# A change to a kernel

A Trainium2 kernel in raw Bass. Each change is traced through the code before it is run; then its result is given, and at the end why.

## The inputs

From the reference program:

~~~python
kernel_name = 'mk_hybrid_d1_jaxref_r8_a91dd8'
~~~

The reference program's inputs, by name, type and shape:

~~~text
L0_attn_a_hidden_states: float32 [8, 512, 128]
L0_attn_a_W_q: float32 [128, 128]
L0_attn_b_ln1_g: float32 [128]
L0_attn_b_ln1_b: float32 [128]
L0_attn_b_ln2_g: float32 [128]
L0_attn_b_ln2_b: float32 [128]
L0_attn_b_time_decay: float32 [128]
L0_attn_b_time_first: float32 [128]
L0_attn_b_time_mix_k: float32 [128]
L0_attn_b_time_mix_v: float32 [128]
L0_attn_b_time_mix_r: float32 [128]
L0_attn_b_att_Wk: float32 [128, 128]
L0_attn_b_att_Wv: float32 [128, 128]
L0_attn_b_att_Wr: float32 [128, 128]
L0_attn_b_att_Wo: float32 [128, 128]
L0_attn_b_cm_k: float32 [128]
L0_attn_b_cm_r: float32 [128]
L0_attn_b_ffn_Wk: float32 [512, 128]
L0_attn_b_ffn_Wr: float32 [128, 128]
L0_attn_b_ffn_Wv: float32 [128, 512]
L0_ffn_router_w: float32 [8, 128]
L0_ffn_router_b: float32 [8]
L0_ffn_w1: float32 [8, 128, 512]
L0_ffn_b1: float32 [8, 512]
L0_ffn_w2: float32 [8, 512, 128]
L0_ffn_b2: float32 [8, 128]
L0_ffn_gamma: float32 [128]
L0_ffn_beta: float32 [128]
~~~

## The kernel

This version passes the check below. Parts that the changes do not touch are left out, as marked.

~~~python
from contextlib import ExitStack
import concourse.bass as bass
from concourse import mybir
from concourse.alu_op_type import AluOpType as ALU
F32 = mybir.dt.float32
ACT = mybir.ActivationFunctionType
P = 128
EPS = 1e-5
MIN_LOG = -1e38
STAGES = 4
QUIET_UNTIL = 2
WARM_UP = 16
DMA = 16
VECTORS = ["ln1_g", "ln1_b", "ln2_g", "ln2_b", "decay", "first", "mix_k", "mix_v", "mix_r", "cm_k", "cm_r", "b2"]
class At:
    def __init__(self, values, offset, active=True, quiet=False):
        self.values, self.offset, self.active, self.quiet = values, offset, active, quiet
        self.done, self.before = values[1][offset + 1], values[1][offset]
        self.looped = not isinstance(self.before, int)
        self.later = self.looped or self.before > 0
        self.first = not self.later
    def count(self, more=0, each=1):
        return self.values[each][self.offset + more]
    def freed(self, users):
        return users[:1] if self.looped else [(s, n) for s, n in users if n > 0]
def step(program):
    def run(b, *args, **more):
        if b.active:
            program(b, *args, **more)
    return run
def hybrid_layer(nc, hidden, w_q, w1, w2, b1, wk, wv, wr, wo, f_wk, f_wr, f_wv, vectors, gamma, beta, out):
    B, T, C = hidden.shape
    J = T // P
    H = w1.shape[1] // P
    assert C == P and f_wk.shape[1] == H * P
    with ExitStack() as ctx:
        def sb(name, shape):
            return ctx.enter_context(nc.sbuf_tensor(name, shape, F32))
        def sem(name):
            return ctx.enter_context(nc.semaphore(name))
        def rows(name):
            return sb(name, [P, J, P])
        def cols(name):
            return sb(name, [P, T])
# ... lines 45 to 51 left out
        VEC = sb("VEC", [P, len(VECTORS)])
        GAMMA = sb("GAMMA", [P, C])
        BETA = sb("BETA", [P, J, C])
        IDENT = sb("IDENT", [P, P])
        ONE = sb("ONE", [P, 1])
        WDEC = sb("WDEC", [P, 1])
        WEXP = sb("WEXP", [P, 1])
        WROW = sb("WROW", [P, T])
        MEAN = sb("MEAN", [P, P])
# ... lines 61 to 63 left out
        K_EPS, K_NEG, K_RSQRT = (sb(n, [P, 2 * J]) for n in ("K_EPS", "K_NEG", "K_RSQRT"))
        def vec(name):
            n = VECTORS.index(name)
            return VEC[:, n:n + 1]
        banks = [ctx.enter_context(nc.psum_tensor(f"bank{n}", [P, T], F32)) for n in range(8)]
# ... lines 69 to 81 left out
        class Norm:
            def __init__(self, n, kind="plain"):
                self.stats = sb(n + "_stats", [P, J, 6])
                self.mv = sb(n + "_mv", [P, J, 2])
                self.ve = sb(n + "_ve", [P, 2 * J])
                self.tmp = sb(n + "_tmp", [P, J])
                self.carry = sb(n + "_carry", [P, 1])
                self.nm = sb(n + "_nm", [P, J])
                self.rs = sb(n + "_rs", [P, 2 * J])
                self.nb = sb(n + "_nb", [P, J])
                self.back = sb(n + "_back", [P, J])
                self.stats_done = sem(n + "_stats_done")
                self.mv_ready = sem(n + "_mv_ready")
                self.ve_ready = sem(n + "_ve_ready")
                self.rs_ready = sem(n + "_rs_ready")
                if kind != "scale only":
                    self.nb_ready = sem(n + "_nb_ready")
                if kind == "twice":
                    self.tmp_ready = sem(n + "_tmp_ready")
                    self.q_ready = sem(n + "_q_ready")
        class Ffn:
            def __init__(self, n, x, x_ready, y_out, out_used, banks):
                self.bank_T, self.bank_h, self.bank_z = banks["T"], banks["h"], banks["z"]
                self.z_rows = self.bank_z[:].rearrange("p (j c) -> p j c", j=J)
                self.x, self.x_ready = x, x_ready
                self.norm, self.znorm = Norm(n + "_y"), Norm(n + "_z", "scale only")
                self.xb, self.xb_ready = rows(n + "_xb"), sem(n + "_xb_ready")
                self.y, self.y_ready = rows(n + "_y"), sem(n + "_y_ready")
                self.yT_psum = sem(n + "_yT_psum")
                self.yTb, self.yTb_ready = cols(n + "_yTb"), sem(n + "_yTb_ready")
                self.h = sb(n + "_h", [P, H, T])
                self.h_psum = [sem(f"{n}_h{f}_psum") for f in range(H)]
                self.h_ready = [sem(f"{n}_h{f}_ready") for f in range(H)]
                self.z_psum = sem(n + "_z_psum")
                self.zg, self.zg_ready = rows(n + "_zg"), sem(n + "_zg_ready")
                self.out, self.out_ready = y_out, sem(n + "_out_ready")
                self.out_used = out_used
        X0, x0_loaded = rows("X0"), sem("x0_loaded")
        na = Norm("attn")
        XN, xn_ready = rows("XN"), sem("xn_ready")
        xnT_psum, xnT_ready = sem("xnT_psum"), sem("xnT_ready")
        XNT = cols("XNT")
        GRAM, gram_psum, gram_ready = sb("GRAM", [P, C]), sem("gram_psum"), sem("gram_ready")
        PROJ, proj_psum, proj_ready = sb("PROJ", [P, C]), sem("proj_psum"), sem("proj_ready")
        attn_psum = sem("attn_psum")
        X1, x1_ready = rows("X1"), sem("x1_ready")
        X2, X3, X4 = rows("X2"), rows("X3"), rows("X4")
        x2_kept = sem("x2_kept")
        stored = sem("stored")
        nt = Norm("tmix", "twice")
        X2K = rows("X2K")
        back_half, back_ready = sem("back_half"), sem("back_ready")
        N, n_ready = rows("N"), sem("n_ready")
        nT_psum = sem("nT_psum")
        XA, xa_ready = sb("XA", [P, T + 1]), sem("xa_ready")
# ... lines 137 to 159 left out
        o_psum = sem("o_psum")
        U1, u1_ready = rows("U1"), sem("u1_ready")
        X2U, x2u_ready = rows("X2U"), sem("x2u_ready")
        ncm = Norm("cmix")
        NC, nc_ready = rows("NC"), sem("nc_ready")
        ncT_psum = sem("ncT_psum")
        XC, xc_ready = sb("XC", [P, T + 1]), sem("xc_ready")
# ... lines 167 to 169 left out
        kk_psum = [sem(f"kk{f}_psum") for f in range(H)]
        KR, kr_ready = sb("KR", [P, H, T]), [sem(f"kr{f}_ready") for f in range(H)]
        KK, kk_ready = sb("KK", [P, H, T]), [sem(f"kk{f}_ready") for f in range(H)]
        kv_psum, r2_psum = sem("kv_psum"), sem("r2_psum")
# ... lines 174 to 180 left out
        f1 = Ffn("f1", X1, x1_ready, X2, [(x2_kept, DMA), (n_ready, 1)], f1_banks)
        f2 = Ffn("f2", X3, x3_ready, X4, [(stored, DMA)], f2_banks)
        x2_ready, x4_ready = f1.out_ready, f2.out_ready
        def each_iteration(engines, body, after_first=None, dma_counts=()):
            first, last = STAGES, B
# ... lines 186 to 189 left out
            def numbers(i):
                return {each: {k: max(0, min(i + k, B)) * each for k in span} for each in (1, DMA)}
# ... lines 192 to 196 left out
                def held(value, name):
                    register = engines.alloc_register(name)
                    engines.reg_mov(register, value)
                    return engines.snap(register)
# ... lines 201 to 211 left out
            def load_x0(b):
                if b.later:
                    sp.wait_ge(x1_ready, b.before)
                sp.dma_start(X0[:], of(x0_dram, b)).then_inc(x0_loaded, DMA)
            @step
            def keep_x2(b):
                sp.wait_ge(x2_ready, b.done)
                if b.later:
                    sp.wait_ge(x2u_ready, b.before)
                sp.dma_start(X2K[:], X2[:]).then_inc(x2_kept, DMA)
            @step
            def store(b):
                sp.wait_ge(x4_ready, b.done)
                sp.dma_start(of(out_dram, b), X4[:]).then_inc(stored, DMA)
            def of(dram, b):
                return dram[bass.ds(b.count() * T, T), :].rearrange("(j p) c -> p j c", p=P)
            def iteration(s0, s1, s2, s3):
                load_x0(s0)
                keep_x2(s2)
                store(s3)
# ... lines 232 to 247 left out
        def _(pool):
            pool.memset(K_EPS[:], EPS).then_inc(const_ready, 1)
            pool.memset(K_NEG[:], -1.0).then_inc(const_ready, 1)
            pool.memset(K_RSQRT[:], -0.5).then_inc(const_ready, 1)
            pool.memset(ONE[:], 1.0).then_inc(const_ready, 1)
            pool.memset(MEAN[:], 1.0 / C).then_inc(const_ready, 1)
# ... lines 254 to 261 left out
            @step
            def scale(b, n, users, with_bias=True):
                pool.wait_ge(n.mv_ready, b.done)
                for s in users:
                    if b.later:
                        pool.wait_ge(s, b.before)
                pool.tensor_tensor(n.ve[:, 0:J], n.mv[:, :, 1], K_EPS[:, 0:J], ALU.add).then_inc(n.ve_ready, 1)
                if with_bias:
                    pool.tensor_tensor(n.nm[:], n.mv[:, :, 0], K_NEG[:, 0:J], ALU.mult)
                pool.wait_ge(n.ve_ready, b.done)
                pool.tensor_tensor(n.rs[:, 0:J], n.ve[:, 0:J], K_RSQRT[:, 0:J], ALU.pow).then_inc(n.rs_ready, 1)
                if with_bias:
                    pool.wait_ge(n.rs_ready, b.done)
                    pool.tensor_tensor(n.nb[:], n.nm[:], n.rs[:, 0:J], ALU.mult).then_inc(n.nb_ready, 1)
            @step
            def scale_twice(b, n):
                pool.wait_ge(n.mv_ready, b.done)
                if b.later:
                    pool.wait_ge(back_ready, b.before)
                if b.later:
                    pool.wait_ge(n_ready, b.before)
                pool.tensor_tensor(n.ve[:, J:], n.mv[:, :, 1], K_EPS[:, 0:J], ALU.add).then_inc(n.ve_ready, 1)
                pool.tensor_tensor(n.nm[:], n.mv[:, :, 0], K_NEG[:, 0:J], ALU.mult)
                pool.wait_ge(n.ve_ready, b.done)
                pool.tensor_tensor(n.tmp[:], n.ve[:, J:], K_EPS[:, 0:J], ALU.mult).then_inc(n.tmp_ready, 1)
                pool.wait_ge(n.tmp_ready, b.done)
                pool.tensor_tensor(n.ve[:, 0:J], n.mv[:, :, 1], n.tmp[:], ALU.add).then_inc(n.q_ready, 1)
                pool.wait_ge(n.q_ready, b.done)
                pool.tensor_tensor(n.rs[:], n.ve[:], K_RSQRT[:], ALU.pow).then_inc(n.rs_ready, 1)
                pool.wait_ge(n.rs_ready, b.done)
                pool.tensor_tensor(n.nb[:], n.nm[:], n.rs[:, 0:J], ALU.mult).then_inc(n.nb_ready, 1)
            @step
            def back_scale(b, n):
                pool.wait_ge(n.rs_ready, b.done)
                if b.later:
                    pool.wait_ge(u1_ready, b.before)
                pool.tensor_tensor(n.tmp[:], n.ve[:, 0:J], n.rs[:, 0:J], ALU.mult).then_inc(back_half, 1)
                pool.wait_ge(back_half, b.done)
                pool.tensor_tensor(n.back[:], n.tmp[:], n.rs[:, J:], ALU.mult).then_inc(back_ready, 1)
            def iteration(s0, s1, s2, s3):
                scale(s0, na, [xn_ready])
                scale(s1, f1.znorm, [f1.out_ready], with_bias=False)
                scale(s2, ncm, [nc_ready])
                scale_twice(s1, nt)
                scale(s3, f2.znorm, [f2.out_ready], with_bias=False)
                back_scale(s1, nt)
                scale(s0, f1.norm, [f1.y_ready])
                scale(s2, f2.norm, [f2.y_ready])
            each_iteration(pool, iteration)
        @block.vector
        def _(dve):
            v = nc.vector
            @step
            def stats(b, n, src, src_ready, each=1):
                dve.wait_ge(src_ready, b.count(1, each))
                if b.later:
                    dve.wait_ge(n.mv_ready, b.before)
                for j in range(J):
                    last = v.bn_stats(n.stats[:, j, :], src[:, j, :])
                last.then_inc(n.stats_done, 1)
            @step
            def mean_var(b, n, scale_ready):
                if b.later:
                    dve.wait_ge(scale_ready, b.before)
                dve.wait_ge(n.stats_done, b.done)
                v.memset(n.carry[:], 0.0)
                for j in range(J):
                    last = v.bn_aggr(n.mv[:, j, :], n.stats[:, j, :])
                last.then_inc(n.mv_ready, 1)
            @step
            def attn_out(b):
                dve.wait_ge(attn_psum, b.done)
                if b.later:
                    dve.wait_ge(f1.y_ready, b.before)
                if b.later:
                    dve.wait_ge(f1.xb_ready, b.before)
                v.tensor_tensor(X1[:], bank_aA[:].rearrange("p (j c) -> p j c", j=J), X0[:], ALU.add).then_inc(x1_ready, 1)
            @step
            def ffn_residual(b, f):
                if b.first:
                    dve.wait_ge(loaded["ffn"], 5 * DMA)
                dve.wait_ge(f.x_ready, b.done)
                if b.later:
                    dve.wait_ge(f.out_ready, b.before)
                v.tensor_tensor(f.xb[:], f.x[:], BETA[:], ALU.add).then_inc(f.xb_ready, 1)
            @step
            def ffn_gain(b, f):
                if b.first:
                    dve.wait_ge(loaded["ffn"], 5 * DMA)
                dve.wait_ge(f.z_psum, b.done)
                if b.later:
                    dve.wait_ge(f.out_ready, b.before)
                v.tensor_tensor(f.zg[:], f.z_rows, GAMMA[:].unsqueeze(1).broadcast_to([P, J, C]), ALU.mult).then_inc(f.zg_ready, 1)
            @step
            def ffn_out(b, f):
                dve.wait_ge(f.znorm.rs_ready, b.done)
                dve.wait_ge(f.zg_ready, b.done)
                dve.wait_ge(f.xb_ready, b.done)
                for s, each in f.out_used:
                    if b.later:
                        dve.wait_ge(s, b.count(0, each))
                for j in range(J):
                    last = v.scalar_tensor_tensor(f.out[:, j, :], f.zg[:, j, :], f.znorm.rs[:, j:j + 1], f.xb[:, j, :],
                                                  ALU.mult, ALU.add)
                last.then_inc(f.out_ready, 1)
            @step
            def change(b, x, x_ready, diff, diff_ready, diff_used):
                dve.wait_ge(x_ready, b.done)
                for s in diff_used:
                    if b.later:
                        dve.wait_ge(s, b.before)
                v.tensor_tensor(diff[:], x[:, 1:], x[:, 0:T], ALU.subtract).then_inc(diff_ready, 1)
            @step
            def mix(b, x, diff, diff_ready, weight, dst, dst_ready, dst_used):
                dve.wait_ge(diff_ready, b.done)
                if b.later:
                    dve.wait_ge(dst_used, b.before)
                v.scalar_tensor_tensor(dst[:], diff[:], vec(weight), x[:, 0:T], ALU.mult, ALU.add).then_inc(dst_ready, 1)
            @step
            def running_max(b):
                dve.wait_ge(k_psum, b.done)
                if b.later:
                    dve.wait_ge(diff_ready, b.before)
                v.tensor_tensor_scan(PP[:, 1:], WROW[:], bank_k[:], MIN_LOG, ALU.add, ALU.max).then_inc(pp_ready, 1)
            @step
            def differences(b):
# ... lines 388 to 390 left out
                if b.later:
                    dve.wait_ge(high_ready, b.before)
                v.scalar_tensor_tensor(DIFF[:, 0, :], PP[:, 0:T], WDEC[:], bank_k[:], ALU.add, ALU.subtract)
                v.scalar_tensor_tensor(DIFF[:, 1, :], bank_k[:], vec("first"), PP[:, 0:T],
                                       ALU.add, ALU.subtract).then_inc(diff_ready, 1)
            @step
            def exponents_low(b):
                dve.wait_ge(diff_ready, b.done)
                if b.later:
                    dve.wait_ge(ea_ready, b.before)
                v.tensor_scalar(LOW[:], DIFF[:], 0.0, None, ALU.min).then_inc(low_ready, 1)
            @step
            def exponents_high(b):
                dve.wait_ge(diff_ready, b.done)
                if b.later:
                    dve.wait_ge(eb_ready, b.before)
                v.tensor_scalar(HIGH[:], DIFF[:], 0.0, None, ALU.max).then_inc(high_ready, 1)
            @step
            def new_values(b):
                dve.wait_ge(eb_ready, b.done)
                dve.wait_ge(v_psum, b.done)
                if b.later:
                    dve.wait_ge(ab_ready, b.before)
                v.tensor_tensor(EV[:], EB[:, 0, :], bank_v[:], ALU.mult).then_inc(ev_ready, 1)
            @step
            def first_values(b):
                dve.wait_ge(ea_ready, b.done)
                dve.wait_ge(v_psum, b.done)
                if b.later:
                    dve.wait_ge(nd_ready, b.before)
                v.tensor_tensor(EA[:, 1, :], EA[:, 2, :], bank_v[:], ALU.mult).then_inc(m2_ready, 1)
            @step
            def denominator_sum(b):
                dve.wait_ge(ea_ready, b.done)
                dve.wait_ge(eb_ready, b.done)
                if b.later:
                    dve.wait_ge(m1_ready, b.before)
                v.tensor_tensor_scan(AB[:, 1, 1:], EA[:, 0, :], EB[:, 0, :], 0.0, ALU.mult, ALU.add).then_inc(b_ready, 1)
            @step
            def numerator_sum(b):
                dve.wait_ge(ev_ready, b.done)
                dve.wait_ge(ea_ready, b.done)
                if b.later:
                    dve.wait_ge(m1_ready, b.before)
                v.tensor_tensor_scan(AB[:, 0, 1:], EA[:, 0, :], EV[:], 0.0, ALU.mult, ALU.add).then_inc(ab_ready, 1)
            @step
            def weighted(b):
                dve.wait_ge(b_ready, b.done)
                dve.wait_ge(ab_ready, b.done)
                if b.later:
                    dve.wait_ge(nd_ready, b.before)
                v.tensor_tensor(M1[:], AB[:, :, 0:T], EB[:, 1:2, :].broadcast_to([P, 2, T]), ALU.mult).then_inc(m1_ready, 1)
            @step
            def with_current(b):
# ... lines 445 to 448 left out
                if b.later:
                    dve.wait_ge(dn_ready, b.before)
                v.tensor_tensor(ND[:], M1[:], EA[:, 1:3, :], ALU.add).then_inc(nd_ready, 1)
            @step
            def gate_sum(b):
                dve.wait_ge(nd_ready, b.done)
                dve.wait_ge(er_ready, b.done)
                if b.later:
                    dve.wait_ge(ld_ready, b.before)
                v.scalar_tensor_tensor(DN[:], ER[:], 1.0, ND[:, 1, :], ALU.add, ALU.mult).then_inc(dn_ready, 1)
            @step
            def gate_log(b):
                dve.wait_ge(ld_ready, b.done)
                if b.later:
                    dve.wait_ge(rc_ready, b.before)
                v.scalar_tensor_tensor(RL[:], bank_r[:], 0.0, LD[:], ALU.min, ALU.subtract).then_inc(rl_ready, 1)
            @step
            def gated(b):
                dve.wait_ge(rc_ready, b.done)
                if b.later:
                    dve.wait_ge(o_psum, b.before)
                v.tensor_tensor(RW[:], ND[:, 0, :], RC[:], ALU.mult).then_inc(rw_ready, 1)
            @step
            def tmix_out(b):
                dve.wait_ge(o_psum, b.done)
                dve.wait_ge(back_ready, b.done)
                if b.later:
                    dve.wait_ge(nc_ready, b.before)
                if b.later:
                    dve.wait_ge(x2u_ready, b.before)
                o = bank_o[:].rearrange("p (j c) -> p j c", j=J)
                for j in range(J):
                    last = v.scalar_tensor_tensor(U1[:, j, :], N[:, j, :], nt.back[:, j:j + 1], o[:, j, :],
                                                  ALU.mult, ALU.add)
                last.then_inc(u1_ready, 1)
            @step
            def tmix_residual(b):
                dve.wait_ge(u1_ready, b.done)
                dve.wait_ge(x2_kept, b.count(1, DMA))
                if b.later:
                    dve.wait_ge(x3_ready, b.before)
                v.tensor_tensor(X2U[:], X2K[:], U1[:], ALU.add).then_inc(x2u_ready, 1)
            @step
            def cgate_log(b):
                dve.wait_ge(ld2_ready, b.done)
                if b.later:
                    dve.wait_ge(sg_ready, b.before)
                v.scalar_tensor_tensor(RL2[:], bank_r2[:], 0.0, LD2[:], ALU.min, ALU.subtract).then_inc(rl2_ready, 1)
            @step
            def cmix_gated(b):
                dve.wait_ge(sg_ready, b.done)
                dve.wait_ge(kv_psum, b.done)
                if b.later:
                    dve.wait_ge(x3_ready, b.before)
                v.tensor_tensor(KVS[:], bank_kv[:], SG[:], ALU.mult).then_inc(kvs_ready, 1)
            @step
            def cmix_out(b):
                dve.wait_ge(kvs_ready, b.done)
                dve.wait_ge(x2u_ready, b.done)
                if b.later:
                    dve.wait_ge(f2.y_ready, b.before)
                if b.later:
                    dve.wait_ge(f2.xb_ready, b.before)
                v.tensor_tensor(X3[:], KVS[:].rearrange("p (j c) -> p j c", j=J), X2U[:], ALU.add).then_inc(x3_ready, 1)
            def iteration(s0, s1, s2, s3):
                with_current(s2)
                gate_sum(s2)
                stats(s0, na, X0, x0_loaded, each=DMA)
                gate_log(s2)
                mean_var(s0, na, na.nb_ready)
                stats(s1, f1.znorm, f1.z_rows, f1.z_psum)
                gated(s2)
                ffn_gain(s1, f1)
                mean_var(s1, f1.znorm, f1.znorm.rs_ready)
                tmix_out(s2)
                stats(s2, ncm, U1, u1_ready)
                mean_var(s2, ncm, ncm.nb_ready)
                ffn_out(s1, f1)
                ffn_residual(s3, f2)
                stats(s1, nt, X2, x2_ready)
                mean_var(s1, nt, back_ready)
                attn_out(s0)
                tmix_residual(s2)
                stats(s0, f1.norm, X1, f1.x_ready)
                change(s2, XC, xc_ready, DC, dc_ready, [xk2_ready, xr2_ready])
                mix(s2, XC, DC, dc_ready, "cm_r", XR2, xr2_ready, r2_psum)
                mean_var(s0, f1.norm, f1.norm.nb_ready)
                mix(s2, XC, DC, dc_ready, "cm_k", XK2, xk2_ready, kk_psum[H - 1])
                stats(s3, f2.znorm, f2.z_rows, f2.z_psum)
                ffn_residual(s0, f1)
                ffn_gain(s3, f2)
                change(s1, XA, xa_ready, DX, dx_ready, [xk_ready, xv_ready, xr_ready])
                mean_var(s3, f2.znorm, f2.znorm.rs_ready)
                mix(s1, XA, DX, dx_ready, "mix_k", XK, xk_ready, k_psum)
                mix(s1, XA, DX, dx_ready, "mix_v", XV, xv_ready, v_psum)
                mix(s1, XA, DX, dx_ready, "mix_r", XR, xr_ready, r_psum)
                running_max(s1)
                cgate_log(s2)
                differences(s1)
                ffn_out(s3, f2)
                exponents_low(s1)
                cmix_gated(s2)
                exponents_high(s1)
                cmix_out(s2)
                stats(s2, f2.norm, X3, f2.x_ready)
                denominator_sum(s1)
                new_values(s1)
                mean_var(s2, f2.norm, f2.norm.nb_ready)
                numerator_sum(s1)
                first_values(s1)
                weighted(s1)
# ... lines 560 to 576 left out
            def decay_along_tokens():
# ... lines 578 to 581 left out
                dve.wait_ge(decay_row, 1)
                v.tensor_scalar(WROW[:], WROW[:], WDEC[:], None, ALU.add).then_inc(decay_row, 1)
                dve.wait_ge(decay_row, 2)
                centre_ffn()
            each_iteration(dve, iteration, after_first=decay_along_tokens, dma_counts=(1, -1, -3))
        @block.scalar
        def _(act):
            a = nc.scalar
            @step
            def normed(b, n, src, dst, dst_ready, dst_used):
                act.wait_ge(n.nb_ready, b.done)
                for s in dst_used:
                    if b.later:
                        act.wait_ge(s, b.before)
                for j in range(J):
                    last = a.activation(dst[:, j, :], src[:, j, :], ACT.Identity, scale=n.rs[:, j:j + 1], bias=n.nb[:, j:j + 1])
                last.then_inc(dst_ready, 1)
            @step
            def evacuate(b, src, src_ready, dst, dst_ready, dst_used):
                act.wait_ge(src_ready, b.done)
                for s in dst_used:
                    if b.later:
                        act.wait_ge(s, b.before)
                a.activation(dst, src, ACT.Copy).then_inc(dst_ready, 1)
            @step
            def evacuate_affine(b, src_ready, bank, dst, gain, shift, dst_ready, dst_used):
                act.wait_ge(src_ready, b.done)
                for s in dst_used:
                    if b.later:
                        act.wait_ge(s, b.before)
                a.activation(dst[:, 1:], bank[:], ACT.Identity, scale=vec(gain), bias=vec(shift)).then_inc(dst_ready, 1)
            @step
            def ffn_y_bias(b, f):
                act.wait_ge(f.yT_psum, b.done)
                if b.first:
                    act.wait_ge(b2_centred, 1)
                if b.later:
                    act.wait_ge(f.z_psum, b.before)
                a.activation(f.yTb[:], f.bank_T[:], ACT.Identity, bias=B2C[:]).then_inc(f.yTb_ready, 1)
            @step
            def ffn_relu(b, f, n):
                if b.first:
                    act.wait_ge(b1_ready, 1)
                act.wait_ge(f.h_psum[n], b.done)
                if b.later:
                    act.wait_ge(f.z_psum, b.before)
                a.activation(f.h[:, n, :], f.bank_h[n][:], ACT.Relu, bias=B1C[:, n:n + 1]).then_inc(f.h_ready[n], 1)
            @step
            def exp_low(b):
                act.wait_ge(low_ready, b.done)
                if b.later:
                    act.wait_ge(nd_ready, b.before)
                a.activation(EA[:, 0:3:2, :], LOW[:], ACT.Exp).then_inc(ea_ready, 1)
            @step
            def exp_high(b):
                act.wait_ge(high_ready, b.done)
                if b.later:
                    act.wait_ge(m1_ready, b.before)
                a.activation(EB[:], HIGH[:], ACT.Exp, scale=-1.0).then_inc(eb_ready, 1)
            @step
            def one(b, dst, src, func, src_ready, dst_ready, dst_used, **more):
                act.wait_ge(src_ready, b.done)
                if b.later:
                    act.wait_ge(dst_used, b.before)
                a.activation(dst[:], src[:], func, **more).then_inc(dst_ready, 1)
            @step
            def cmix_relu(b, n):
                act.wait_ge(kk_psum[n], b.done)
                if b.later:
                    act.wait_ge(kk_ready[n], b.before)
                a.activation(KR[:, n, :], bank_kk[n][:], ACT.Relu).then_inc(kr_ready[n], 1)
            @step
            def cmix_square(b, n):
                act.wait_ge(kr_ready[n], b.done)
                if b.later:
                    act.wait_ge(kv_psum, b.before)
                a.activation(KK[:, n, :], KR[:, n, :], ACT.Square).then_inc(kk_ready[n], 1)
            def iteration(s0, s1, s2, s3):
                cmix_square(s3, 2)
                cmix_square(s3, 3)
                one(s3, SG, RL2, ACT.Exp, rl2_ready, sg_ready, kvs_ready)
                normed(s1, f1.norm, X1, f1.y, f1.y_ready, [f1.yT_psum])
                exp_low(s2)
                ffn_y_bias(s1, f1)
                exp_high(s2)
                one(s2, AR, bank_r, ACT.Abs, r_psum, ar_ready, er_ready)
                ffn_relu(s1, f1, 0)
                ffn_relu(s1, f1, 1)
                one(s2, ER, AR, ACT.Exp, ar_ready, er_ready, dn_ready, scale=-1.0)
                ffn_relu(s1, f1, 2)
                normed(s3, f2.norm, X3, f2.y, f2.y_ready, [f2.yT_psum])
                ffn_relu(s1, f1, 3)
                one(s2, LD, DN, ACT.Ln, dn_ready, ld_ready, rl_ready)
                ffn_y_bias(s3, f2)
                one(s2, RC, RL, ACT.Exp, rl_ready, rc_ready, rw_ready)
                ffn_relu(s3, f2, 2)
                normed(s0, na, X0, XN, xn_ready, [xnT_psum, gram_psum])
                ffn_relu(s3, f2, 0)
                ffn_relu(s3, f2, 1)
                evacuate(s0, bank_aG[:, 0:C], gram_psum, GRAM[:], gram_ready, [proj_psum])
                evacuate(s0, bank_aT[:], xnT_psum, XNT[:], xnT_ready, [attn_psum])
                evacuate(s0, bank_aP[:, 0:C], proj_psum, PROJ[:], proj_ready, [attn_psum])
                normed(s2, ncm, U1, NC, nc_ready, [ncT_psum])
                ffn_relu(s3, f2, 3)
                evacuate_affine(s2, ncT_psum, bank_cT, XC, "ln2_g", "ln2_b", xc_ready, [xk2_ready, xr2_ready])
                normed(s1, nt, X2, N, n_ready, [nT_psum, u1_ready])
                one(s2, AR2, bank_r2, ACT.Abs, r2_psum, ar2_ready, er2_ready)
                evacuate_affine(s1, nT_psum, bank_tT, XA, "ln1_g", "ln1_b", xa_ready, [xk_ready, xv_ready, xr_ready])
                one(s2, ER2, AR2, ACT.Exp, ar2_ready, er2_ready, ld2_ready, scale=-1.0)
                cmix_relu(s2, 1)
                cmix_relu(s2, 0)
                one(s2, LD2, ER2, ACT.Ln, er2_ready, ld2_ready, rl2_ready, bias=ONE[:])
                cmix_square(s2, 0)
                cmix_relu(s2, 2)
                cmix_square(s2, 1)
                cmix_relu(s2, 3)
            a.preload_act_table_set("natural_log_exp_and_others")
            act.wait_ge(loaded["first"], 2 * DMA)
            a.activation(WEXP[:], vec("decay"), ACT.Exp).then_inc(decay_exp, 1)
            act.wait_ge(decay_exp, 1)
            a.mul(WDEC[:], WEXP[:], -1.0).then_inc(decay_ready, 1)
            act.wait_ge(const_ready, 6)
            act.wait_ge(pads_ready, 4)
            each_iteration(act, iteration)
        @block.tensor
        def _(pe):
            t_ = nc.tensor
            def warm_up(b, norm, bank):
                if b.quiet:
                    pe.wait_ge(norm.mv_ready, b.done)
                    for _ in range(WARM_UP):
                        t_.transpose(bank[:, 0:P], IDENT[:], IDENT[:])
            def transposed(src, bank, done):
                for j in range(J):
                    last = t_.transpose(bank[:, j * P:(j + 1) * P], src[:, j, :], IDENT[:])
                last.then_inc(done, 1)
            @step
            def attn_transpose(b, users):
                for s, count in b.freed(users):
                    pe.wait_ge(s, count)
                warm_up(b, na, bank_aT)
                pe.wait_ge(xn_ready, b.done)
                transposed(XN, bank_aT, xnT_psum)
            @step
            def attn_gram(b, users):
                pe.wait_ge(xn_ready, b.done)
                for s, count in b.freed(users):
                    pe.wait_ge(s, count)
                for j in range(J):
                    last = t_.matmul(bank_aG[:, 0:C], XN[:, j, :], XN[:, j, :], start=(j == 0), stop=(j == J - 1))
                last.then_inc(gram_psum, 1)
            @step
            def attn_proj(b, users):
                if b.first:
                    pe.wait_ge(loaded["first"], 2 * DMA)
                pe.wait_ge(gram_ready, b.done)
                for s, count in b.freed(users):
                    pe.wait_ge(s, count)
                t_.matmul(bank_aP[:, 0:C], Wq[:], GRAM[:], start=True, stop=True).then_inc(proj_psum, 1)
            @step
            def attn_apply(b, users):
                pe.wait_ge(proj_ready, b.done)
                pe.wait_ge(xnT_ready, b.done)
                for s, count in b.freed(users):
                    pe.wait_ge(s, count)
                for j in range(J):
                    last = t_.matmul(bank_aA[:, j * C:(j + 1) * C], XNT[:, j * P:(j + 1) * P], PROJ[:], start=True, stop=True)
                last.then_inc(attn_psum, 1)
            @step
            def ffn_transpose(b, f, users):
                for s, count in b.freed(users):
                    pe.wait_ge(s, count)
                warm_up(b, f.norm, f.bank_T)
                pe.wait_ge(f.y_ready, b.done)
                transposed(f.y, f.bank_T, f.yT_psum)
            @step
            def ffn_hidden(b, f, n, users):
                if b.first:
                    pe.wait_ge(loaded["ffn"], 5 * DMA)
                pe.wait_ge(f.yTb_ready, b.done)
                for s, count in b.freed(users):
                    pe.wait_ge(s, count)
                t_.matmul(f.bank_h[n][:], W1[:, n * P:(n + 1) * P], f.yTb[:], start=True, stop=True).then_inc(f.h_psum[n], 1)
            @step
            def ffn_start(b, f, users):
                pe.wait_ge(f.yTb_ready, b.done)
                for s, count in b.freed(users):
                    pe.wait_ge(s, count)
                for j in range(J):
                    t_.matmul(f.bank_z[:, j * C:(j + 1) * C], f.yTb[:, j * P:(j + 1) * P], IDENT[:], start=(j == 0), stop=False,
                              is_transpose=True, skip_group_check=True)
            @step
            def ffn_down(b, f, n):
                if b.first:
                    pe.wait_ge(w2_centred, 1)
                pe.wait_ge(f.h_ready[n], b.done)
                for j in range(J):
                    last = t_.matmul(f.bank_z[:, j * C:(j + 1) * C], f.h[:, n, j * P:(j + 1) * P], W2[:, n, :], start=False,
                                     stop=(n == H - 1), skip_group_check=True)
                if n == H - 1:
                    last.then_inc(f.z_psum, 1)
            @step
            def tmix_transpose(b, users):
                for s, count in b.freed(users):
                    pe.wait_ge(s, count)
                warm_up(b, nt, bank_tT)
                pe.wait_ge(n_ready, b.done)
                transposed(N, bank_tT, nT_psum)
            @step
            def tmix_product(b, x, x_ready, w, bank, done, users):
                if b.first:
                    pe.wait_ge(loaded["tmix"], 4 * DMA)
                pe.wait_ge(x_ready, b.done)
                for s, count in b.freed(users):
                    pe.wait_ge(s, count)
                t_.matmul(bank[:], w[:], x[:], start=True, stop=True).then_inc(done, 1)
            @step
            def tmix_o(b, users):
                if b.first:
                    pe.wait_ge(loaded["tmix"], 4 * DMA)
                pe.wait_ge(rw_ready, b.done)
                for s, count in b.freed(users):
                    pe.wait_ge(s, count)
                for j in range(J):
                    last = t_.matmul(bank_o[:, j * C:(j + 1) * C], RW[:, j * P:(j + 1) * P], Wo[:], start=True, stop=True)
                last.then_inc(o_psum, 1)
            @step
            def cmix_transpose(b, users):
                for s, count in b.freed(users):
                    pe.wait_ge(s, count)
                warm_up(b, ncm, bank_cT)
                pe.wait_ge(nc_ready, b.done)
                transposed(NC, bank_cT, ncT_psum)
            @step
            def cmix_up(b, n, users):
                if b.first:
                    pe.wait_ge(loaded["cmix"], 3 * DMA)
                pe.wait_ge(xk2_ready, b.done)
                for s, count in b.freed(users):
                    pe.wait_ge(s, count)
                t_.matmul(bank_kk[n][:], FWk[:, n * P:(n + 1) * P], XK2[:], start=True, stop=True).then_inc(kk_psum[n], 1)
            @step
            def cmix_down(b, n, users=()):
                if b.first:
                    pe.wait_ge(loaded["cmix"], 3 * DMA)
                pe.wait_ge(kk_ready[n], b.done)
                for s, count in b.freed(users):
                    pe.wait_ge(s, count)
                for j in range(J):
                    last = t_.matmul(bank_kv[:, j * C:(j + 1) * C], KK[:, n, j * P:(j + 1) * P], FWv[:, n, :],
                                     start=(n == 0 and j == 0), stop=(n == H - 1), skip_group_check=True)
                if n == H - 1:
                    last.then_inc(kv_psum, 1)
            @step
            def cmix_r(b, users):
                if b.first:
                    pe.wait_ge(loaded["cmix"], 3 * DMA)
                pe.wait_ge(xr2_ready, b.done)
                for s, count in b.freed(users):
                    pe.wait_ge(s, count)
                for j in range(J):
                    last = t_.matmul(bank_r2[:, j * C:(j + 1) * C], XR2[:, j * P:(j + 1) * P], FWr[:], start=True, stop=True)
                last.then_inc(r2_psum, 1)
            def iteration(s0, s1, s2, s3):
                cmix_down(s3, 1)
                cmix_down(s3, 2)
                cmix_down(s3, 3)
                tmix_product(s2, XR, xr_ready, Wr, bank_r, r_psum,
                             [(kr_ready[0], s2.before), (x1_ready, s0.before), (proj_ready, s0.before), (rl_ready, s2.before)])
                ffn_transpose(s1, f1, [(kr_ready[2], s2.before), (f1.zg_ready, s1.before), (f1.yTb_ready, s1.before)])
                tmix_product(s2, XV, xv_ready, Wv, bank_v, v_psum,
                             [(xa_ready, s1.before), (f2.h_ready[1], s3.before), (f1.h_ready[3], s1.before), (m2_ready, s2.before)])
                ffn_hidden(s1, f1, 1,
                           [(diff_ready, s1.before), (kr_ready[1], s2.before), (f2.h_ready[3], s3.before), (f2.yTb_ready, s3.before), (f1.h_ready[1], s1.before)])
                ffn_hidden(s1, f1, 0,
                           [(f2.zg_ready, s3.before), (xnT_ready, s0.before), (f2.h_ready[0], s3.before), (f1.h_ready[2], s1.before), (f1.h_ready[0], s1.before)])
                ffn_start(s1, f1, [(f1.yTb_ready, s1.done), (kr_ready[2], s2.before), (f1.zg_ready, s1.before)])
                ffn_hidden(s1, f1, 2,
                           [(f1.h_ready[0], s1.done), (f2.zg_ready, s3.before), (xnT_ready, s0.before), (f2.h_ready[0], s3.before), (f1.h_ready[2], s1.before)])
                ffn_down(s1, f1, 0)
                ffn_hidden(s1, f1, 3,
                           [(m2_ready, s2.done), (xa_ready, s1.before), (f2.h_ready[1], s3.before), (f1.h_ready[3], s1.before)])
                ffn_down(s1, f1, 1)
                ffn_transpose(s3, f2,
                              [(f1.h_ready[1], s1.done), (diff_ready, s1.before), (kr_ready[1], s2.before), (f2.h_ready[3], s3.before), (f2.yTb_ready, s3.before)])
                ffn_down(s1, f1, 2)
                ffn_down(s1, f1, 3)
                ffn_hidden(s3, f2, 0,
                           [(f1.h_ready[2], s1.done), (f1.h_ready[0], s1.done), (f2.zg_ready, s3.before), (xnT_ready, s0.before), (f2.h_ready[0], s3.before)])
                ffn_hidden(s3, f2, 2, [(rl2_ready, s2.before), (f2.h_ready[2], s3.before)])
                tmix_o(s2, [(kr_ready[3], s2.before), (xc_ready, s2.before), (u1_ready, s2.before)])
                ffn_hidden(s3, f2, 3,
                           [(f2.yTb_ready, s3.done), (f1.h_ready[1], s1.done), (diff_ready, s1.before), (kr_ready[1], s2.before), (f2.h_ready[3], s3.before)])
                ffn_hidden(s3, f2, 1,
                           [(f1.h_ready[3], s1.done), (m2_ready, s2.done), (xa_ready, s1.before), (f2.h_ready[1], s3.before)])
                attn_transpose(s0,
                               [(f2.h_ready[0], s3.done), (f1.h_ready[2], s1.done), (f1.h_ready[0], s1.done), (f2.zg_ready, s3.before), (xnT_ready, s0.before)])
                attn_gram(s0, [(kvs_ready, s2.before), (gram_ready, s0.before)])
                attn_proj(s0,
                          [(rl_ready, s2.done), (kr_ready[0], s2.before), (x1_ready, s0.before), (proj_ready, s0.before)])
                ffn_start(s3, f2,
                          [(xnT_ready, s0.done), (f2.h_ready[0], s3.done), (f1.h_ready[2], s1.done), (f1.h_ready[0], s1.done), (f2.zg_ready, s3.before)])
                attn_apply(s0,
                           [(proj_ready, s0.done), (rl_ready, s2.done), (kr_ready[0], s2.before), (x1_ready, s0.before)])
                ffn_down(s3, f2, 0)
                cmix_transpose(s2, [(u1_ready, s2.done), (kr_ready[3], s2.before), (xc_ready, s2.before)])
                ffn_down(s3, f2, 1)
                ffn_down(s3, f2, 2)
                ffn_down(s3, f2, 3)
                cmix_r(s2, [(f2.h_ready[2], s3.done), (rl2_ready, s2.before)])
                tmix_transpose(s1,
                               [(f2.h_ready[1], s3.done), (f1.h_ready[3], s1.done), (m2_ready, s2.done), (xa_ready, s1.before)])
                cmix_up(s2, 1,
                        [(f2.h_ready[3], s3.done), (f2.yTb_ready, s3.done), (f1.h_ready[1], s1.done), (diff_ready, s1.before), (kr_ready[1], s2.before)])
                cmix_up(s2, 0,
                        [(x1_ready, s0.done), (proj_ready, s0.done), (rl_ready, s2.done), (kr_ready[0], s2.before)])
                cmix_up(s2, 2, [(f1.zg_ready, s1.done), (f1.yTb_ready, s1.done), (kr_ready[2], s2.before)])
                cmix_up(s2, 3, [(xc_ready, s2.done), (u1_ready, s2.done), (kr_ready[3], s2.before)])
                tmix_product(s1, XK, xk_ready, Wk, bank_k, k_psum,
                             [(kr_ready[1], s2.done), (f2.h_ready[3], s3.done), (f2.yTb_ready, s3.done), (f1.h_ready[1], s1.done), (diff_ready, s1.before)])
                cmix_down(s2, 0, [(gram_ready, s0.done), (kvs_ready, s2.before)])
            def centre_ffn():
                pe.wait_ge(const_ready, 6)
                pe.wait_ge(loaded["first"], 2 * DMA)
                t_.matmul(banks[7][:, 0:1], MEAN[:], vec("b2"), start=True, stop=True).then_inc(b2_mean_psum, 1)
                pe.wait_ge(loaded["ffn"], 5 * DMA)
                pe.wait_ge(b2_centred, 1)
                for n in range(H):
                    last = t_.matmul(banks[7][:, 2 + n:3 + n], W1[:, n * P:(n + 1) * P], B2C[:], start=True, stop=True)
                last.then_inc(b1_part_psum, 1)
            pe.wait_ge(ident_ready, 1)
            each_iteration(pe, iteration, after_first=centre_ffn)
def kernel(**inputs):
# ... lines 915 to 921 left out
    C = hidden.shape[2]
    J = hidden.shape[1] // P
# ... lines 924 to 927 left out
    laid = {
# ... lines 929 to 933 left out
        "gamma": np.tile(ffn["gamma"], (P, 1)), "beta": np.tile(ffn["beta"], (P, J)),
    }
    nc = bacc.Bacc("TRN2", target_bir_lowering=False, num_devices=1)
    arrays, args = {}, []
    for name, a in laid.items():
        a = np.ascontiguousarray(a)
        arrays["in_" + name] = a
        args.append(nc.dram_tensor("in_" + name, a.shape, mybir.dt.from_np(a.dtype), kind="ExternalInput").ap())
    args.append(nc.dram_tensor("out_x", hidden.shape, F32, kind="ExternalOutput").ap())
# ... lines 943 to 945 left out
~~~

## The check

Each version is built for the chip and then run in the instruction-level simulator with its race detector on. The run must end, and the outputs must be finite and agree with the reference within bounds. A version can fail by a data race, a semaphore race, a deadlock, NaN or inf, wrong values, a read of memory that it has not written, or a refusal by the build. The simulator fills memory that was never written with NaN and refuses most reads of bytes that still belong to an earlier tile.

## Change 1, to the kernel above

~~~diff
--- before.py
+++ after.py
@@ -105,6 +105,7 @@
                 self.z_rows = self.bank_z[:].rearrange("p (j c) -> p j c", j=J)
                 self.x, self.x_ready = x, x_ready
                 self.norm, self.znorm = Norm(n + "_y"), Norm(n + "_z", "scale only")
+                self.sq, self.var = rows(n + "_sq"), sb(n + "_var", [P, J])
                 self.xb, self.xb_ready = rows(n + "_xb"), sem(n + "_xb_ready")
                 self.y, self.y_ready = rows(n + "_y"), sem(n + "_y_ready")
                 self.yT_psum = sem(n + "_yT_psum")
@@ -274,6 +275,15 @@
                     pool.wait_ge(n.rs_ready, b.done)
                     pool.tensor_tensor(n.nb[:], n.nm[:], n.rs[:, 0:J], ALU.mult).then_inc(n.nb_ready, 1)
             @step
+            def ffn_scale(b, f):
+                n = f.znorm
+                pool.wait_ge(n.mv_ready, b.done)
+                if b.later:
+                    pool.wait_ge(f.out_ready, b.before)
+                pool.tensor_tensor(n.ve[:, 0:J], f.var[:], K_EPS[:, 0:J], ALU.add).then_inc(n.ve_ready, 1)
+                pool.wait_ge(n.ve_ready, b.done)
+                pool.tensor_tensor(n.rs[:, 0:J], n.ve[:, 0:J], K_RSQRT[:, 0:J], ALU.pow).then_inc(n.rs_ready, 1)
+            @step
             def scale_twice(b, n):
                 pool.wait_ge(n.mv_ready, b.done)
                 if b.later:
@@ -300,10 +310,10 @@
                 pool.tensor_tensor(n.back[:], n.tmp[:], n.rs[:, J:], ALU.mult).then_inc(back_ready, 1)
             def iteration(s0, s1, s2, s3):
                 scale(s0, na, [xn_ready])
-                scale(s1, f1.znorm, [f1.out_ready], with_bias=False)
+                ffn_scale(s1, f1)
                 scale(s2, ncm, [nc_ready])
                 scale_twice(s1, nt)
-                scale(s3, f2.znorm, [f2.out_ready], with_bias=False)
+                ffn_scale(s3, f2)
                 back_scale(s1, nt)
                 scale(s0, f1.norm, [f1.y_ready])
                 scale(s2, f2.norm, [f2.y_ready])
@@ -348,7 +358,7 @@
             def ffn_gain(b, f):
                 if b.first:
                     dve.wait_ge(loaded["ffn"], 5 * DMA)
-                dve.wait_ge(f.z_psum, b.done)
+                dve.wait_ge(f.znorm.mv_ready, b.done)
                 if b.later:
                     dve.wait_ge(f.out_ready, b.before)
                 v.tensor_tensor(f.zg[:], f.z_rows, GAMMA[:].unsqueeze(1).broadcast_to([P, J, C]), ALU.mult).then_inc(f.zg_ready, 1)
@@ -516,10 +526,8 @@
                 stats(s0, na, X0, x0_loaded, each=DMA)
                 gate_log(s2)
                 mean_var(s0, na, na.nb_ready)
-                stats(s1, f1.znorm, f1.z_rows, f1.z_psum)
                 gated(s2)
                 ffn_gain(s1, f1)
-                mean_var(s1, f1.znorm, f1.znorm.rs_ready)
                 tmix_out(s2)
                 stats(s2, ncm, U1, u1_ready)
                 mean_var(s2, ncm, ncm.nb_ready)
@@ -534,11 +542,9 @@
                 mix(s2, XC, DC, dc_ready, "cm_r", XR2, xr2_ready, r2_psum)
                 mean_var(s0, f1.norm, f1.norm.nb_ready)
                 mix(s2, XC, DC, dc_ready, "cm_k", XK2, xk2_ready, kk_psum[H - 1])
-                stats(s3, f2.znorm, f2.z_rows, f2.z_psum)
                 ffn_residual(s0, f1)
                 ffn_gain(s3, f2)
                 change(s1, XA, xa_ready, DX, dx_ready, [xk_ready, xv_ready, xr_ready])
-                mean_var(s3, f2.znorm, f2.znorm.rs_ready)
                 mix(s1, XA, DX, dx_ready, "mix_k", XK, xk_ready, k_psum)
                 mix(s1, XA, DX, dx_ready, "mix_v", XV, xv_ready, v_psum)
                 mix(s1, XA, DX, dx_ready, "mix_r", XR, xr_ready, r_psum)
@@ -619,6 +625,14 @@
                     act.wait_ge(f.z_psum, b.before)
                 a.activation(f.yTb[:], f.bank_T[:], ACT.Identity, bias=B2C[:]).then_inc(f.yTb_ready, 1)
             @step
+            def ffn_var(b, f):
+                act.wait_ge(f.z_psum, b.done)
+                if b.later:
+                    act.wait_ge(f.znorm.rs_ready, b.before)
+                for j in range(J):
+                    last = a.activation(f.sq[:, j, :], f.z_rows[:, j, :], ACT.Square, scale=C ** -0.5, accum_out=f.var[:, j:j + 1])
+                last.then_inc(f.znorm.mv_ready, 1)
+            @step
             def ffn_relu(b, f, n):
                 if b.first:
                     act.wait_ge(b1_ready, 1)
@@ -671,6 +685,7 @@
                 ffn_relu(s1, f1, 2)
                 normed(s3, f2.norm, X3, f2.y, f2.y_ready, [f2.yT_psum])
                 ffn_relu(s1, f1, 3)
+                ffn_var(s1, f1)
                 one(s2, LD, DN, ACT.Ln, dn_ready, ld_ready, rl_ready)
                 ffn_y_bias(s3, f2)
                 one(s2, RC, RL, ACT.Exp, rl_ready, rc_ready, rw_ready)
@@ -685,6 +700,7 @@
                 ffn_relu(s3, f2, 3)
                 evacuate_affine(s2, ncT_psum, bank_cT, XC, "ln2_g", "ln2_b", xc_ready, [xk2_ready, xr2_ready])
                 normed(s1, nt, X2, N, n_ready, [nT_psum, u1_ready])
+                ffn_var(s3, f2)
                 one(s2, AR2, bank_r2, ACT.Abs, r2_psum, ar2_ready, er2_ready)
                 evacuate_affine(s1, nT_psum, bank_tT, XA, "ln1_g", "ln1_b", xa_ready, [xk_ready, xv_ready, xr_ready])
                 one(s2, ER2, AR2, ACT.Exp, ar2_ready, er2_ready, ld2_ready, scale=-1.0)
~~~

### Trace

1. Hunks in order.
- `Ffn.__init__`: adds `sq` ([P, J, P]) and `var` ([P, J]) in SBUF, for f1 and f2.
- Pool: adds `ffn_scale`, which reads `f.var` and writes `znorm.ve` and `znorm.rs`.
- Pool iteration: the two `scale(..., with_bias=False)` calls become `ffn_scale`.
- DVE `ffn_gain`: the wait moves from `f.z_psum` to `f.znorm.mv_ready`.
- DVE iteration: drops `stats` and `mean_var` of both znorms.
- ACT: adds `ffn_var`, which reads bank z, writes `sq` and `var`, and increments `znorm.mv_ready`.
- ACT iteration: places `ffn_var(s1, f1)` after `ffn_relu(s1, f1, 3)`, and `ffn_var(s3, f2)` after `normed(s1, nt, ...)`.

2. Space. `banks` are [P, T] fp32, and the Trainium skill's PSUM page gives 2 KiB per bank, so T is at most 512 and J at most 4. Each `sq` takes at most 2048 bytes per partition and each `var` 16 bytes, about 4.1 KiB for both instances. The kernel's tensors come to roughly 86 units of 2 KiB, near 172 KiB before the change, so about 176 KiB after it. That is well under the usable space. No semaphore is added.

3. Operands. ACT reads fp32 PSUM and writes fp32 SBUF. `Square` is already used in `cmix_square` under the preloaded set. `f.z_rows[:, j, :]` and `f.sq[:, j, :]` are both [P, 128], and `f.var[:, j:j + 1]` is [P, 1]. Pool reads `f.var[:]` as [P, J] beside `K_EPS[:, 0:J]`, all in SBUF, so GpSimd never touches PSUM.

4. Value. `scale=C ** -0.5` with C = 128 gives the sum of z²/128 over 128 elements, the mean square. Does that equal the variance? It does only if z has zero mean per token. Bank z holds transposed `yTb` plus h·W2. `y` is normalised with no gain, `B2C` is a centred bias, and `ffn_down` waits for `w2_centred`. The old output path multiplied by `znorm.rs` with no mean term (`"scale only"`), so it already needed zero mean. The body of `centre_ffn` on the DVE side is left out; its names and this use agree. The rest is rounding.

5. Does `accum_out` start from stale `var`? ACT's accumulator output adds the fp32 results along the free dim of one instruction. Each of the four calls has its own column, so no column collects two sums. All four columns are written before `last.then_inc(f.znorm.mv_ready, 1)`, since the skill's PSUM page describes the ScalarE queue as strict FIFO. `normed` likewise places its increment on the last of four calls.

6. Counts on `znorm.mv_ready`. The only increments were in `mean_var(s1, f1.znorm, ...)` and `mean_var(s3, f2.znorm, ...)`, both removed. Now there is one per batch from ACT. Batch 0 gives 1, and both `ffn_scale` and `ffn_gain` wait for 1; batch 1 gives 2; the last gives B. `warm_up` uses `f.norm.mv_ready`, a different semaphore. `znorm.mv` and `znorm.stats` have no remaining reader: `ffn_out` reads only `znorm.rs`.

7. Reuse of `var`. Batch b overwrites `var` after `znorm.rs_ready >= b.before`. Pool raises that count from the pow, which follows `ve_ready` from the add that read `var`. For batch 1 the wait is 1, after batch 0's read. `sq` has no reader, and its previous writer finished before that `mv_ready`, so the same chain orders the rewrite. Closed.

8. Reuse of `ve` and `rs`. `ffn_scale` waits `f.out_ready` at `b.before`. `ffn_out` incremented it after waiting for `rs_ready`, so both the old pow's read of `ve` and DVE's reads of `rs` are over.

9. Bank z: can ACT and DVE read it together, a collision by the skill's PSUM page? `ffn_gain` waits `f.znorm.mv_ready` at `b.done`, which follows all four ACT reads. The lost direct `z_psum` wait is carried by ACT's own `z_psum` wait. Later PE writers of f1's bank, `cmix_up(s2, 2)` and the next `ffn_transpose`, list `f1.zg_ready`, now after both readers. For f2, `ffn_hidden(s1, f1, 0)`, `ffn_hidden(s1, f1, 2)`, `ffn_hidden(s3, f2, 0)`, `attn_transpose` and `ffn_start(s3, f2)` list `f2.zg_ready` at `s3.before`, so ACT's read is covered too.

10. Deadlock at `ffn_var(s1, f1)`. It needs PE through `ffn_down(s1, f1, 3)`. PE before that needs `ffn_transpose(s3, f2)`, whose `f2.y_ready` comes from ACT's `normed(s3, f2.norm, ...)`, earlier in the queue. `ffn_hidden` 3 needs `m2_ready` at `s2.done`, from DVE `first_values` in the previous DVE iteration. That needs `ea_ready` and `eb_ready` from `exp_low(s2)` and `exp_high(s2)`, both earlier on ACT, and `v_psum`, earlier on PE. DVE's preceding `cmix_gated` needs `sg_ready`, also earlier on ACT. Nothing there needs `LD` or later ACT work.

11. DVE then reaches `gate_log(s2)`, needing `ld_ready`, issued by ACT just after `ffn_var`. `ffn_gain(s1, f1)` needs `mv_ready`, issued before `LD`. Pool's `ffn_scale(s1, f1)` sits behind `scale(s0, na, ...)`, fed by a DVE `mean_var` ahead of `ffn_gain`. `ffn_out(s1, f1)` follows these. No cycle.

12. Deadlock at `ffn_var(s3, f2)`. PE's `ffn_down(s3, f2, 3)` follows `attn_transpose`, `attn_proj`, `attn_apply` and `cmix_transpose`. Their ACT inputs `xn_ready`, `gram_ready`, `xnT_ready`, `proj_ready` and `nc_ready`, and `h_ready[3]`, are all produced earlier in the ACT list. `normed(s1, nt)` just before needs Pool `scale_twice`, fed by DVE `mean_var(s1, nt, ...)`, ahead of `ffn_gain(s3, f2)`. Pool runs `scale_twice` before `ffn_scale(s3, f2)`. DVE's `change(s2, XC, ...)` before that gain needs `xc_ready`, also earlier on ACT. No cycle.

13. First and last trips. At `b.first` the skipped `rs_ready` and `out_ready` waits guard nothing yet. Inactive steps vanish on all engines through `@step`. `each_iteration` is partly left out; the new steps use only `done` and `before` of s1 and s3, which these engines already use.

14. Weighing. No fault was found. The riskiest new access is ACT's read of bank z beside DVE's read; `dve.wait_ge(f.znorm.mv_ready, b.done)` orders it. The remaining doubt lies in the unseen centring code and in how the builder attaches an increment to an activation with an accumulator output. The forecast is a pass.

Verdict before the run: it passes the check (chance of passing: 90 in 100).

### Result

The version passed the check. It also gave the right result on a Trainium2 chip.

## Why change 1 passed

A near version failed with a data race:

~~~text
PsumBankConflict: PSUM bank conflict (core 0): Activation READ(bank6) and the earlier DVE READ(bank6) both use PSUM bank 6, partitions 0-31, and nothing orders them: the earlier instruction is DVE instruction #46 and engine Activation is only synchronized with DVE instructions through #36.
Prior Instruction I-549 : DVE TensorTensor wait:S[f1_z_psum]>=1 out=[dt.float32@f1_zg_set:[[512, 128], [1, 512]]] in=[dt.float32@bank6_set:[[512, 128], [1, 512]], dt.float32@GAMMA_set:[[128, 128], [0, 4], [1, 128]]] op=AluOpType.mult  update:S[f1_zg_ready]++1
[cut]
~~~

From that version to this one (the hunks that bear on the fault; 5 others are left out):

~~~diff
--- before.py
+++ after.py
@@ -359,5 +359,5 @@
                 if b.first:
                     dve.wait_ge(loaded["ffn"], 5 * DMA)
-                dve.wait_ge(f.z_psum, b.done)
+                dve.wait_ge(f.znorm.mv_ready, b.done)
                 if b.later:
                     dve.wait_ge(f.out_ready, b.before)
~~~

`ffn_var` moves the variance of z from DVE to ACT, so two engines now read bank z: ACT for `f.sq` and `f.var`, and DVE in `ffn_gain`. The easiest place to break is an overlap of these reads. The Trainium skill's PSUM page says that two engines on one bank and quadrant collide even when both only read.

`dve.wait_ge(f.znorm.mv_ready, b.done)` prevents it. ACT raises `mv_ready` on the last of its J activations, after its own wait on `z_psum`, so the DVE read follows both PE's writes and ACT's reads.

The near version kept `dve.wait_ge(f.z_psum, b.done)` in `ffn_gain`. Its message names that read, I-549, with `wait:S[f1_z_psum]>=1` on bank6. The ACT reader's own line is cut; it is likely `ffn_var`. ACT was synchronized with DVE only through instruction #36, while the read was #46.

The same wait makes `zg_ready` imply that ACT has finished. To cover the two reads of z, PE's later writers of these banks therefore need only `f1.zg_ready` or `f2.zg_ready`. `var` is kept for its reader by ACT's wait on `f.znorm.rs_ready` at `b.before`. The accumulated squares over C equal the variance because z has zero mean, which the scale-only output path already required.

The trace in hindsight. The forecast was right. Step 9 decided it: it asked whether ACT and DVE can read bank z together, and closed it with the changed wait and the later writers' `zg_ready` entries. Step 2's "roughly 86 units of 2 KiB" cannot be recounted, since allocations are left out; its added size recounts to 2 × (2048 + 16) = 4128 bytes, which is 4.03 KiB, so its "about 4.1 KiB" is slightly high, with no effect on the verdict. Step 4 leaned on the unseen centring code, and step 13 on the partly unseen `each_iteration`. The pass settles the space for this shape, the values within the check's bounds, and the doubt over an increment on an activation with an accumulator output; the reported chip run gave the right result too.

To carry over. When a reduction over a PSUM bank moves to another engine while the old engine still reads that bank, check that one read waits for the other's completion, and that the bank's next writer waits on a semaphore that implies both reads are done.
